# A change to a kernel

A Trainium2 kernel in raw Bass. Each change is traced through the code before it is run; then its result is given, and at the end why.

## The inputs

The reference program's inputs, by name, type and shape:

~~~text
x: float32 [50000, 128]
src: int32 [25000]
dst: int32 [25000]
edge_attr_128: float32 [25000, 128]
edge_type_1001: int32 [25000]
edge_weight: float32 [25000]
L0_gnn_W_self: float32 [2, 128, 128]
L0_gnn_b_self: float32 [2, 128]
L0_gnn_W_neigh: float32 [2, 128, 128]
L0_gnn_b_neigh: float32 [2, 128]
L0_gnn_layer_bias: float32 [2, 128]
L0_gnn_W_agg: float32 [128, 128]
L0_gnn_b_agg: float32 [128]
L1_gnn_W_lin: float32 [128, 128]
L1_gnn_b_lin: float32 [128]
L1_gnn_W_msg: float32 [128, 128]
L1_gnn_b_msg: float32 [128]
L1_gnn_W_upd: float32 [256, 128]
L1_gnn_b_upd: float32 [128]
L2_gnn_W1: float32 [256, 256]
L2_gnn_b1: float32 [256]
L2_gnn_ln_g: float32 [256]
L2_gnn_ln_b: float32 [256]
L2_gnn_W2: float32 [256, 128]
L2_gnn_b2: float32 [128]
L3_gnn_rel_emb: float32 [1001, 128]
L3_gnn_W1: float32 [128, 128]
L3_gnn_W2: float32 [128, 128]
L3_gnn_ln1_g: float32 [128]
L3_gnn_ln1_b: float32 [128]
L3_gnn_ln2_g: float32 [128]
L3_gnn_ln2_b: float32 [128]
~~~

## The kernel

This version passes the check below. Parts that the changes do not touch are left out, as marked.

~~~python
from contextlib import ExitStack
import concourse.bass as bass
from concourse import mybir
F32 = mybir.dt.float32
F16 = mybir.dt.float16
BF16 = mybir.dt.bfloat16
I32 = mybir.dt.int32
U16 = mybir.dt.uint16
ALU = mybir.AluOpType
ACT = mybir.ActivationFunctionType
AX_X = mybir.AxisListType.X
PE_ENGINE = mybir.EngineType.PE
ACT_ENGINE = mybir.EngineType.Activation
POOL_ENGINE = mybir.EngineType.Pool
P = 128
D = 128
N = 50000
E = 25000
NREL = 1001
HID = 256
K = 4
ROWS = K * P
GROUPS = -(-N // ROWS)
LAST_NODES = (N - (GROUPS - 1) * ROWS) // K
XROWS = GROUPS * ROWS
TILES = -(-E // P)
FULL_PARTS = E // TILES
REST = E - FULL_PARTS * TILES
BATCHES = TILES // K
STEPS = GROUPS + TILES - 1
FOURS = -(-STEPS // K)
CHUNKS = 7
PARTS_AT = (0, 13, 25, 37, BATCHES)
MEMBERS = TILES + K * PARTS_AT[2]
# ... lines 35 to 41 stand in the diff
NEED = 104
EVAC = 4
ROW_RING = 8
FIELDS = 8
RECORD = {"dst": FIELDS + D, "src": FIELDS}
SRC, DST, WEIGHT, TYPE, EDGE, DKEY, SKEY = range(7)
SLOPE = 0.2
EPS = 1e-5
BOTH = 4
SETTLE = None
IN_RANGE = "the table is built on the chip from counts of tiles and groups, which bound it"
def pipeline(engine, n, unroll, stages):
    ahead = min(item[1] for item in stages if item)
    stages = [item and (item[0], item[1] - ahead) for item in stages]
    lag_max = max(item[1] for item in stages if item)
    def step(j, u):
        for item in stages:
            if item is SETTLE:
                engine.drain()
                continue
            stage, lag = item
            slot = (u - lag) % unroll
            q = j + (u - lag - slot) // unroll
            i = q * unroll + slot
            if not isinstance(i, int) or 0 <= i < n:
                stage(i, q, slot)
    for t in range(n + lag_max):
        step(t // unroll, t % unroll)
def up_to(n, stage):
    def held(i, q, slot):
        if not isinstance(i, int) or i < n:
            stage(i, q, slot)
    return held
def later(i, behind):
    return not isinstance(i, int) or i >= behind
def program(nc, t, out):
    ctx = ExitStack()
    with ctx:
        def sb(name, shape, dt=F32):
            return ctx.enter_context(nc.sbuf_tensor(name, shape, dt))
        def sem(name):
            return ctx.enter_context(nc.semaphore(name))
        def dram(name, shape, dt=F32):
            return nc.dram_tensor(name, shape, dt).ap()
        x1_d, xa_d, xc_d, x5_d = (dram(f"nodes_{n}", (XROWS, D)) for n in ("l0", "a", "c", "l3"))
# ... lines 87 to 97 left out
        node_of = sb("node_of", [P, ROWS], F16)
        iota_t = sb("iota_t", [P, STEPS + 3])
# ... lines 100 to 134 left out
        place = {"src": sb("place_src", [P, TILES], I32)}
        sorted_by = {"dst": sb("sorted_by_dst", [P, TILES, FIELDS], I32)}
        node_at = {n: sb(f"node_at_{n}", [P, STEPS]) for n in ("dst", "src")}
# ... lines 138 to 143 left out
        group_at = {"src": sb("group_at_src", [P, STEPS + 3])}
        pick0 = {"src": sb("pick0_src", [P, STEPS])}
        pick1 = {"src": sb("pick1_src", [TILES - P, STEPS])}
# ... lines 147 to 169 left out
        past = front("past", [GROUPS, STEPS + 3], BF16)
        past_ring = front("past_ring", [GROUPS, 56], BF16)
        tile_at = front("tile_at", [P, STEPS + 3])
        tab_i = front("tab_i", [1, 4, STEPS + 3], I32)
        place["dst"] = front("place_dst", [P, TILES], I32)
        group_at["dst"] = front("group_at_dst", [P, STEPS + 3])
        pick0["dst"] = front("pick0_dst", [P, STEPS])
        pick1["dst"] = front("pick1_dst", [TILES - P, STEPS])
# ... lines 178 to 185 left out
        rel_sq = front("rel_sq", [91, 11, D])
        front.at = turned
        linked = front("linked_row", [GROUPS, ROWS], BF16)
        front.at = turned
        degree = front("degree", [GROUPS, ROWS])
        inverse = front("inverse", [GROUPS, ROWS])
        remain = front("remain", [GROUPS, ROWS])
        rel_ss = front("rel_ss", [91, 11])
        rel_nm = front("rel_nm", [91, 11])
        ones = front("ones", [P, P])
        below_p = front("below_p", [P, P])
        upto_p = front("upto_p", [P, P])
        iota_e = front("iota_e", [P, TILES])
        pad = front("pad", [P, TILES])
        src_i = front("src_i", [P, TILES], I32)
        dst_i = front("dst_i", [P, TILES], I32)
        type_i = front("type_i", [P, TILES], I32)
        weight = front("weight", [P, TILES])
        key_i = front("key_i", [P, TILES], I32)
        part_i = front("part_i", [P, TILES], I32)
        bin_f = front("bin_f", [P, TILES])
        low_f = {n: front(f"low_{n}", [P, TILES]) for n in ("dst", "src")}
        member = front("member", [P, MEMBERS, GROUPS], BF16)
        pause = front("pause", [P, 100])
        row = front("row", [P, ROW_RING, K, FIELDS + D], I32)
        counts_at = front.at
        in_eight = front("in_eight", [P, 8, GROUPS])
        counted_to, front.at = front.at, counts_at
        count = front("count", [GROUPS, ROWS])
        front.at = counted_to
        ahead = front("ahead", [P, 8, GROUPS])
        in_all = front("in_all", [P, GROUPS])
        total = front("total", [GROUPS, P])
        spot = front("spot", [P, TILES])
        spot_i = front("spot_i", [P, 28], I32)
        spot_p = front("spot_p", [P, 28], I32)
        spot_t = front("spot_t", [P, 28], I32)
        found = front("found", [P, 2, K, GROUPS])
        low_hit = front("low_hit", [P, 4, ROWS], BF16)
        parts = {n: front(f"parts_{n}", [GROUPS, 3, ROWS], BF16) for n in ("l0", "l3")}
        class Window:
            def __init__(self, name, at, ring, hits, evacs, pair):
                held = Arena(at)
                self.ring, self.hits, self.evacs, self.pair = ring, hits, evacs, pair
# ... lines 230 to 243 stand in the diff
        rel = late("rel", [P, 4, K, D])
        dot4 = late("dot4", [P, 2, K])
        node = Arena(base)
        xin = node("xin", [P, 8, K, D])
        sums = node("sums", [P, 8, ROWS])
        overlaid = node.at
        inv3 = node("inv3", [3, 8, ROWS], BF16)
        xres = node("xres", [P, 4, K, D])
        node.at = overlaid
        inv_all = node("inv_all", [P, 8, ROWS])
        sums2 = node("sums2", [P, 4, ROWS])
        loaded_to = node.at
        xT = node("xT", [P, 4, ROWS])
        nT = node("nT", [P, 4, ROWS])
        res = node("res", [P, 4, K, D])
        xout = node("xout", [P, 4, K, D])
        shared = node.at
        x2T = node("x2T", [P, 2, ROWS])
        above = node("above", [P, 2, ROWS])
        below = node("below", [P, 2, ROWS])
        aff = node("aff", [P, 8, K, D])
        node.at = shared
        xb = node("xb", [P, 8, K, D])
        xbT = node("xbT", [P, 2, ROWS])
        res_b = node("res_b", [P, 4, K, D])
        hid = node("hid", [P, 4, K, HID])
        hidT = node("hidT", [P, 2, 2, ROWS])
        rel_get = node("rel_get", [P, 4, K, D])
        ps = ctx.enter_context(nc.psum_tensor("ps", [P, 8, ROWS], F32))
        products_d3 = ps[:, 0:4, :].rearrange("p b (k d) -> p b k d", k=K)
        s_const = sem("s_const")
        s_cdve = sem("s_cdve")
        s_win = sem("s_win")
        s_rel_in = sem("s_rel_in")
        s_dst = sem("s_dst")
        s_eload = sem("s_eload")
        s_bpart = sem("s_bpart")
        s_brow = sem("s_brow")
        s_comb = sem("s_comb")
        s_bm = sem("s_bm")
        s_relok = sem("s_relok")
        s_relsq = sem("s_relsq")
        s_relss = sem("s_relss")
        s_relnm = sem("s_relnm")
# ... lines 288 to 324 left out
        WINDOWS = {"l0a": ("dst", SRC, t["x"], "weight"), "l0b": ("dst", SRC, x1_d, "weight"),
                   "l1": ("src", DST, xa_d, "plain"),
                   "l3a": ("dst", SRC, xc_d, "rel"), "l3b": ("dst", SRC, x5_d, "rel")}
        BUFFERS = {name: paired if name == "l0a" else single for name in WINDOWS}
        def edge_totals(name):
            w = BUFFERS[name]
            rel_loads = 16 * (WINDOWS[name][3] == "rel")
            made = {"hit": STEPS, "msg": BATCHES, "zero": GROUPS, "step": STEPS, "out": GROUPS * (1 + w.pair), "free": BATCHES * w.pair,
                    "refl": BATCHES * (rel_loads > 0)}
            for b in range(w.ring // K):
                made[f"got{b}"] = 64 * len(range(b, BATCHES, w.ring // K))
            for b in range(4):
                made[f"side{b}"] = (rel_loads + 16 * w.pair) * len(range(b, BATCHES, 4))
            for b in range(w.evacs):
                made[f"st{b}"] = 16 * (1 + w.pair) * len(range(b, GROUPS, w.evacs))
            return made
        PHASES = ("d0", "d1", "d2", "d3a", "d3b")
        def node_totals(phase):
            front, late_a, late_b = {"d0": (3, 0, 0), "d1": (3, 1, 0), "d2": (4, 1, 0),
                                     "d3a": (2, 1, 0), "d3b": (2, 1, 1)}[phase]
            used = {"d0": "tx xT add iv nT mm below act",
                    "d1": "root0 tx xT add iv nT mm act x2 y res var rstd norm",
                    "d2": "root0 tx xT nT mm res var rstd xb txb xbT hm hc hst root1 hrs hn th hT ob o res2 o2 root2 rstd2 norm",
# ... lines 348 to 361 left out
        def counts(kind, totals):
            made = {}
            for name, total in totals.items():
                key = f"{kind}_{name}"
                if name in ("msg", "zero", "step"):
# ... lines 367 to 379 left out
        FEEDS = {"d0": "l0a", "d1": "l0b", "d2": "l1", "d3a": "l3a", "d3b": "l3b"}
        def sums_stored(engine, phase, group=None):
            w, s = BUFFERS[FEEDS[phase]], edge_s[FEEDS[phase]]
            if group is not None:
                engine.wait_ge(*s[f"st{group % w.evacs}"](16 * (1 + w.pair) * (group // w.evacs + 1)))
                return
            for slot in range(w.evacs):
                engine.wait_ge(*s[f"st{slot}"](16 * (1 + w.pair) * len(range(slot, GROUPS, w.evacs))))
        def groups_out(engine, phase, groups):
            engine.wait_ge(*edge_s[FEEDS[phase]]["out"]((1 + BUFFERS[FEEDS[phase]].pair) * groups))
# ... lines 390 to 438 left out
        def _(sp):
            def held(semaphore, value):
                sp.wait_ge(semaphore, value)
                sp.sem_inc(sp_step, 1)
            sp.wait_ge(s_cdve, 1)
            for part, ap in edge_parts("dst", dst_i):
                sp.dma_start(part, ap).then_inc(s_dst, 16)
# ... lines 446 to 448 left out
            for b in range(BATCHES):
# ... lines 450 to 453 left out
                for part, ap in attr_parts(b):
                    sp.dma_start(part, ap).then_inc(s_row[b % ROW_RING], 16)
# ... lines 456 to 480 left out
            def edges(name, n):
# ... lines 482 to 488 left out
                if BUFFERS[name].pair:
# ... lines 490 to 498 left out
            def nodes(phase, front, front_free, late, ready, dest, lag):
                s = node_s[phase]
                sp.wait_ge(*edge_s[FEEDS[phase]]["step"](BUFFERS[FEEDS[phase]].free_below(loaded_to)))
                def fetch_rows(buf, table):
                    def fetch(i, slot, semaphore):
                        p = LAST_NODES if table.shape[0] == N and isinstance(i, int) and i == GROUPS - 1 else P
                        sp.dma_start(buf[0:p, slot, :, :], table[bass.ds(i * ROWS, p * K), :].rearrange("(p k) d -> p k d", k=K))\
                          .then_inc(semaphore, 16)
                    return fetch
                def fetch_block(buf, table, count):
                    def fetch(i, slot, semaphore):
                        sp.dma_start(buf[0:count, slot, :], table[bass.ds(i * count, count), :]).then_inc(semaphore, 16)
                    return fetch
                def fetch_row_to_all(buf, table):
                    def fetch(i, slot, semaphore):
                        sp.dma_start(buf[:, slot, :], table[bass.ds(i, 1), :].rearrange("a n -> (a n)").partition_broadcast(P))\
                          .then_inc(semaphore, 16)
                    return fetch
                KINDS = {"all": fetch_row_to_all, "rows": fetch_rows, "sums": lambda buf, table: fetch_block(buf, table, P),
                         "inv": lambda buf, table: fetch_block(buf, table, 3), "link": lambda buf, table: fetch_block(buf, table, 3 * K)}
                def load(i, q, slot):
# ... lines 520 to 522 left out
                    if isinstance(i, int) and i < 8:
                        sums_stored(sp, phase, i)
                    elif isinstance(i, int) and i == 8:
                        sums_stored(sp, phase)
                    for kind, buf, table in front:
                        KINDS[kind](buf, table)(i, slot, s[f"in{slot}"].sem)
                def late_load(kind, buf, table, name, free):
                    def stage(i, q, slot):
                        if later(i, 4):
                            held(*s[free](i - 3))
                        KINDS[kind](buf, table)(i, slot % 4, s[f"{name}{slot % 4}"].sem)
                    return stage
                def store(i, q, slot):
                    held(*s[ready](i + 1))
                    p = LAST_NODES if dest is out and isinstance(i, int) and i == GROUPS - 1 else P
                    sp.dma_start(dest[bass.ds(i * ROWS, p * K), :].rearrange("(p k) d -> p k d", k=K),
# ... lines 539 to 549 left out
            nodes("d2", [("rows", xin, xa_d), ("sums", sums, sum_d["l1"]), ("all", inv_all, inv_d["l1"]), ("link", link3, linked_d)],
# ... lines 551 to 558 left out
        def _(pool):
            def held(semaphore, value):
                pool.wait_ge(semaphore, value)
                pool.sem_inc(pool_step, 1)
# ... lines 563 to 575 left out
            pool.iota(node_of[:, :], pattern=[[1, K], [K, P]], base=0, channel_multiplier=0, allow_small_or_imprecise_dtypes=True)
            pool.iota(iota_t[:, :], pattern=[[1, STEPS + 3]], base=0, channel_multiplier=0, allow_small_or_imprecise_dtypes=True)
# ... lines 578 to 580 left out
            def scatter(name, rows):
                n = SORTS.index(name)
                for b in range(BATCHES):
# ... lines 584 to 586 left out
                    for k in range(b * K, b * K + K):
                        pool.indirect_dma_start(out=rec_d[name], out_offset=bass.IndirectOffsetOnAxis(ap=place[name][:, k:k + 1], axis=0),
# ... lines 589 to 614 left out
            def edges(name, n):
                stage_begin(pool, n)
                s = edge_s[name]
                by, field, table, kind = WINDOWS[name]
                ring = BUFFERS[name].ring
                for b in range(BATCHES):
                    if b >= ring // K:
                        j = b - ring // K
                        if j % 4 == 0:
                            _, free = nc.values_load_multi_w_load_instructions(
                                ring_tab[by][0:1, j:j + 4], engines=[POOL_ENGINE], min_val=1, max_val=STEPS + 1,
                                skip_runtime_bounds_check_because=IN_RANGE)
                        held(s["step"].sem, free[j % 4] & 511)
                        if BUFFERS[name].pair:
                            pool.sem_inc(s["free"].sem, 1)
                    for k in range(b * K, b * K + K):
                        pool.indirect_dma_start(out=BUFFERS[name].got[0][:, k % ring, :], out_offset=None, in_=table,
                                                in_offset=bass.IndirectOffsetOnAxis(ap=sorted_by[by][:, k, field:field + 1], axis=0))\
                            .then_inc(s[f"got{b % (ring // K)}"].sem, 16)
# ... lines 634 to 638 left out
            def join(i, q, slot):
# ... lines 640 to 643 left out
                pool.tensor_tensor(x2T[:, slot % 2, :], above[:, slot % 2, :], below[:, slot % 2, :], ALU.subtract)\
# ... lines 645 to 673 left out
            def rel_rows(half):
# ... lines 675 to 677 left out
                for k in range(2 * (half % 2), 2 * (half % 2) + 2):
                    pool.indirect_dma_start(out=rel_get[:, b % 4, k, :], out_offset=None, in_=rel_d,
                                            in_offset=bass.IndirectOffsetOnAxis(ap=sorted_by["dst"][:, b * K + k, TYPE:TYPE + 1], axis=0))\
# ... lines 681 to 684 left out
            def d2():
                hidden_root = power("d2", 1, "hst", "hrs")
                first_root = power("d2", 0, "var", "rstd")
                last_root = power("d2", 2, "o2", "rstd2")
# ... lines 689 to 709 left out
            beside("d2", ("hrs", "rstd", "rstd2"), d2)
# ... lines 711 to 718 left out
        def _(dve):
# ... lines 720 to 735 left out
            def members(name, nodes):
# ... lines 737 to 743 left out
                for c in range(4):
# ... lines 745 to 748 left out
                    dve.tensor_tensor(member[:, at:at + n, :],
                                      iota_t[:, 0:GROUPS].rearrange("p (a b) -> p a b", a=1).to_broadcast([P, n, GROUPS]),
                                      bin_f[:, lo:lo + n].rearrange("p (k a) -> p k a", a=1).to_broadcast([P, n, GROUPS]), ALU.is_equal)\
# ... lines 752 to 768 left out
            def places(name):
# ... lines 770 to 783 left out
                for i in range(BATCHES):
# ... lines 785 to 793 left out
                    if j == CHUNKS - 1:
# ... lines 795 to 802 left out
                        dve.scalar_tensor_tensor(out=place[name][:, c], in0=spot_p[:, :], scalar=float(TILES), in1=spot_t[:, :],
# ... lines 804 to 808 left out
            def counts_of(name):
# ... lines 810 to 815 left out
                dve.tensor_tensor(of[:, 1:K, :], upto[:, 1:K, :], upto[:, 0:K - 1, :], ALU.subtract)
                dve.tensor_tensor(of[:, 0, 1:P], upto[:, 0, 1:P], upto[:, K - 1, 0:P - 1], ALU.subtract)
                dve.tensor_tensor(of[:, 0, 0:1], upto[:, 0, 0:1], upto[:, K - 1, P - 1:P], ALU.add)
                dve.drain()
            def in_parts(name, plus, least):
# ... lines 821 to 829 left out
                dve.tensor_tensor(remain[:, :], inverse[:, :], parts[name][:, 0, :], ALU.subtract)
# ... lines 831 to 833 left out
                dve.tensor_tensor(parts[name][:, 2, :], remain[:, :], parts[name][:, 1, :], ALU.subtract).then_inc(s_parts, 1)
                dve.drain()
            def step_tables(name):
# ... lines 837 to 854 left out
                dve.tensor_copy(group_at[name][:, :], ps[:, 7, 0:STEPS + 3])
                dve.tensor_tensor(ring_tab[name][:, 0:BATCHES], ps[0:1, 7, STEPS + 3:STEPS + 3 + BATCHES], iota_t[0:1, K:K + TILES:K], ALU.add)
                dve.drain()
                dve.tensor_tensor(tile_at[:, :], iota_t[:, :], group_at[name][:, :], ALU.subtract)
                dve.drain()
                dve.tensor_scalar(pick0[name][:, :], tile_at[:, 0:STEPS], iota_p[:, 0:1], None, ALU.is_equal)
                dve.tensor_scalar(pick1[name][:, :], tile_at[0:TILES - P, 0:STEPS], iota_p[0:TILES - P, 1:2], None, ALU.is_equal)
# ... lines 862 to 866 left out
                dve.tensor_scalar(wait_tab[name][:, :, 1], tab_i[:, 1, K - 1:STEPS + 3:K], 1, GROUPS, ALU.add, ALU.min)
                dve.drain()
                dve.tensor_scalar(wait_tab[name][:, :, 0], tab_i[:, 3, K - 1:STEPS + 3:K], 1, BATCHES, ALU.add, ALU.min)
# ... lines 870 to 885 left out
            def nodes_of_steps(name):
                n = SORTS.index(name)
                dve.wait_ge(s_tab5, n + 1)
                dve.scalar_tensor_tensor(out=node_at[name][:, :], in0=group_at[name][:, 0:STEPS], scalar=-float(ROWS), in1=ps[:, 7, 0:STEPS],
# ... lines 890 to 912 left out
            dve.tensor_copy(brow[:, 0, BMSG:BMSG + D], ps[0:1, 0, 3 * D:4 * D])
            dve.drain()
            dve.tensor_tensor(brow[:, 0, :], brow[:, 0, :], brow[:, 1, :], ALU.add)
            dve.tensor_tensor(b_l0b[:, :], col3[:, 0:1], col3[:, 1:2], ALU.add)
            dve.drain()
            dve.tensor_tensor(brow[:, 0, :], brow[:, 0, :], brow[:, 2, :], ALU.add)
            dve.tensor_tensor(b_l0b[:, :], b_l0b[:, :], col3[:, 2:3], ALU.add)
            dve.drain()
            dve.tensor_scalar(b_below[:, :], b_l0b[:, :], -SLOPE, None, ALU.mult)
            for i in range(3):
                dve.tensor_copy(bparts[:, i, :], brow[:, i % 2, :])
                dve.drain()
                if i < 2:
                    dve.tensor_tensor(brow[:, (i + 1) % 2, :], brow[:, i % 2, :], bparts[:, i, :], ALU.subtract)
                    dve.drain()
            dve.drain().then_inc(s_bpart, 1)
            dve.wait_ge(s_relnm, 1)
            dve.tensor_scalar(rel_nm[:, :], rel_nm[:, :], 1e-6, None, ALU.max)
            dve.drain()
            dve.reciprocal(rel_ss[:, :], rel_nm[:, :])
            dve.drain()
            dve.tensor_tensor(rel_in[:, :, :], rel_in[:, :, :],
                              rel_ss[:, :].rearrange("p (r a) -> p r a", a=1).to_broadcast([91, 11, D]), ALU.mult)\
               .then_inc(s_relok, 1)
            members("src", src_i)
            places("src")
            counts_of("dst")
            in_parts("l0", 1.0, 1.0)
            in_parts("l3", 0.0, 1.0)
            step_tables("src")
            counts_of("src")
            in_parts("l1", 0.0, 1.0)
            dve.tensor_scalar(linked[:, :], count[:, :], 1.0, None, ALU.min).then_inc(s_parts, 1)
            keys_of_tiles("dst")
            nodes_of_steps("dst")
            stage_end(dve)
            def edges(name, n):
                stage_begin(dve, n)
                s = edge_s[name]
                by, field, table, kind = WINDOWS[name]
                w = BUFFERS[name]
                hit, got, HITS, RING = w.hit, w.got[0], w.hits, w.ring
                made = [0]
                def hits(upto):
# ... lines 957 to 963 stand in the diff
                    return buf[:, (b * K) % RING:(b * K) % RING + K, :]
                def upper(buf, b):
                    return buf[:, (b * K) % RING:(b * K) % RING + K, 1:2 * D:2]
                hits(32)
                for b in range(BATCHES):
                    lots = w.ring // K
                    dve.wait_ge(*s[f"got{b % lots}"](64 * (b // lots + 1)))
                    if kind == "weight":
                        dve.tensor_tensor(four(got, b), four(got, b),
                                          sorted_by[by][:, b * K:b * K + K, WEIGHT:WEIGHT + 1].bitcast(F32).to_broadcast([P, K, D]), ALU.mult)
                        dve.drain()
                    if kind == "rel":
                        dve.wait_ge(*s[f"side{b % 4}"](16 * (b // 4 + 1)))
                        for k in range(K):
                            dve.tensor_tensor_reduce(out=w.rest[0][:, (b * K + k) % RING, :], in0=got[:, (b * K + k) % RING, :], in1=rel[:, b % 4, k, :], scale=-2.0,
                                                     scalar=0.0, op0=ALU.mult, op1=ALU.add, accum_out=dot4[:, b % 2, k:k + 1])
                        dve.drain()
                        for k in range(K):
                            at = (b * K + k) % RING
                            last = dve.scalar_tensor_tensor(out=got[:, at, :], in0=rel[:, b % 4, k, :], scalar=dot4[:, b % 2, k:k + 1],
                                                            in1=got[:, at, :], op0=ALU.mult, op1=ALU.add)
                        last.then_inc(s["refl"].sem, 1)
                        dve.drain()
                    if w.pair:
                        dve.wait_ge(*s[f"side{b % 4}"](16 * (b // 4 + 1)))
                    for n in range(1 + w.pair):
# ... lines 990 to 996 stand in the diff
                if name == "l0b":
                    keys_of_tiles("src")
            def row_stats(*items, behind=1):
                def rows(n, buf, given):
                    def stage(i, q, slot):
                        for there in given:
                            dve.wait_ge(*there(i + 1))
                        for k in range(K):
                            dve.bn_stats(stat[:, n, k, :], buf[:, slot % buf.shape[1], k, :])
                    return stage
                def halves(n):
                    def stage(i, q, slot):
                        for k in range(K):
                            dve.bn_aggr(mv[:, n, slot % 4, k, :], stat[:, n, k, :])
                    return stage
                def moments(n, done):
                    def stage(i, q, slot):
                        at = slot % 4
                        dve.tensor_scalar(negmean[:, n, at, :], mv[:, n, at, :, 0:1].rearrange("p k a -> p (k a)"), -1.0, None, ALU.mult)
                        dve.tensor_scalar(vare[:, n, at, :], mv[:, n, at, :, 1:2].rearrange("p k a -> p (k a)"), EPS, None, ALU.add)\
                           .then_inc(done.sem, 1)
                    return stage
                return ([SETTLE] + [(rows(n, buf, given), lag) for lag, n, buf, done, *given in items] +
                        [(moments(n, done), lag + 1) for lag, n, buf, done, *given in items if behind] +
                        [SETTLE] + [(halves(n), lag) for lag, n, buf, done, *given in items] +
                        ([] if behind else [SETTLE] + [(moments(n, done), lag) for lag, n, buf, done, *given in items]))
            def loaded(s, q, slot, count):
                dve.wait_ge(*s[f"in{slot}"](16 * count * (q + 1)))
            def loaded_late(s, q, slot):
                dve.wait_ge(*s[f"ra{slot % 4}"](16 * (2 * q + slot // 4 + 1)))
            def rows_of(bank):
                return ps[:, bank, :].rearrange("p (k d) -> p k d", k=K)
            def average(s, bank, ready=None, front=None, banks=2):
                def stage(i, q, slot):
                    if ready:
                        dve.wait_ge(*s[ready](i + 1))
                    else:
                        loaded(s, q, slot, front)
                    dve.wait_ge(*s["iv"](i + 1))
                    if later(i, 4):
                        dve.wait_ge(*s["mm"](i - 3))
                    dve.tensor_tensor(nT[:, slot % 4, :], sums[:, slot, :], ps[:, bank + slot % banks, :], ALU.mult).then_inc(s["nT"].sem, 1)
                return stage
            def d0():
                s = node_s["d0"]
                def add_x(i, q, slot):
                    loaded(s, q, slot, 3)
                    dve.wait_ge(*s["xT"](i + 1))
                    dve.tensor_tensor(sums[:, slot, :], sums[:, slot, :], xT[:, slot % 4, :], ALU.add).then_inc(s["add"].sem, 1)
                def leaky(i, q, slot):
                    dve.wait_ge(*s["below"](i + 1))
                    if later(i, 4):
                        dve.wait_ge(*s[f"st{slot % 4}"](16 * (2 * q + slot // 4)))
                    dve.scalar_tensor_tensor(out=xout[:, slot % 4, :, :].rearrange("p k d -> p (k d)"), in0=ps[:, 4 + slot % 4, :],
                                             scalar=0.0, in1=below[:, slot % 2, :], op0=ALU.max, op1=ALU.subtract).then_inc(s["act"].sem, 1)
                pipeline(dve, GROUPS, 8, [SETTLE, (average(s, 0, "add"), 5), (add_x, 4), (leaky, 8)])
            def d1():
                s = node_s["d1"]
                def residual(i, q, slot):
                    dve.wait_ge(*s["y"](i + 1))
                    loaded_late(s, q, slot)
                    if later(i, 4):
                        dve.wait_ge(*s["norm"](i - 3))
                    dve.tensor_tensor(res[:, slot % 4, :, :], rows_of(6 + slot % 2), xres[:, slot % 4, :, :], ALU.add).then_inc(s["res"].sem, 1)
                def shifts(i, q, slot):
                    dve.wait_ge(*s["root0"](i + 1))
                    at = slot % 4
                    dve.tensor_tensor(shift[:, 0, at, :], negmean[:, 0, at, :], rstd[:, 0, at, :], ALU.mult).then_inc(s["rstd"].sem, 1)
                pipeline(dve, GROUPS, 8, [(average(s, 0, "add"), 5), (residual, 10), (shifts, 13)] + row_stats((10, 0, res, s["var"])))
                nodes_of_steps("src")
            def d2():
                s = node_s["d2"]
                def residual(i, q, slot):
                    dve.wait_ge(*s["mm"](i + 1))
                    if later(i, 4):
                        dve.wait_ge(*s["xb"](i - 3))
                    dve.scalar_tensor_tensor(out=res[:, slot % 4, :, :], in0=rows_of(0), scalar=0.0,
                                             in1=xin[:, slot, :, :], op0=ALU.max, op1=ALU.add).then_inc(s["res"].sem, 1)
                def mean(i, q, slot):
                    loaded(s, q, slot, 4)
                    if later(i, 4):
                        dve.wait_ge(*s["mm"](i - 3))
                    dve.tensor_tensor(nT[:, slot % 4, :], sums[:, slot, :], inv_all[:, slot, :], ALU.mult).then_inc(s["nT"].sem, 1)
                def hidden(i, q, slot):
                    if isinstance(i, int) and i == 0:
                        sums_stored(dve, "d2")
                    dve.wait_ge(*s["hm"](i + 1))
                    if later(i, 4):
                        dve.wait_ge(*s["th"](i - 3))
                    dve.tensor_tensor(hid[:, slot % 4, :, :], ps[:, 4:6, :].rearrange("p b (j d) -> p (b j) d", j=2),
                                      b_hid[:, :].rearrange("p (a d) -> p a d", a=1).to_broadcast([P, K, HID]), ALU.add)\
                       .then_inc(s["hc"].sem, 1)
                def hidden_norm(i, q, slot):
                    dve.wait_ge(*s["hrs"](i + 1))
                    at = slot % 4
                    for k in range(K):
                        last = dve.tensor_scalar(hid[:, at, k, :], hid[:, at, k, :], mv[:, 1, at, k, 0:1],
                                          rstd[:, 1, at, k:k + 1], ALU.subtract, ALU.mult)
                    last.then_inc(s["hn"].sem, 1)
                def last_residual(i, q, slot):
                    dve.wait_ge(*s["o"](i + 1))
                    if later(i, 4):
                        dve.wait_ge(*s["norm"](i - 3))
                    dve.scalar_tensor_tensor(out=res_b[:, slot % 4, :, :], in0=xb[:, slot, :, :], scalar=2.0,
                                             in1=rows_of(1), op0=ALU.mult, op1=ALU.add).then_inc(s["res2"].sem, 1)
                pipeline(dve, GROUPS, 8, [(last_residual, 10), (hidden, 6), (hidden_norm, 8), (residual, 2), (mean, 1)] +
                         row_stats((7, 1, hid, s["hst"]), (3, 0, res, s["var"]), (11, 2, res_b, s["o2"]), behind=0))
            def d3(phase, layer):
                s = node_s[phase]
                def add_beta(i, q, slot):
                    dve.wait_ge(*s["scaled"](i + 1))
                    a = aff[:, slot, :, :]
                    if not layer:
                        dve.tensor_tensor(a, a, b3[:, layer:layer + 1, :].to_broadcast([P, K, D]), ALU.add).then_inc(s["norm"].sem, 1)
                        return
                    dve.wait_ge(*s["shifted"](i + 1))
                    dve.tensor_tensor(a, a, rows_of(6 + slot % 2), ALU.add).then_inc(s["res2"].sem, 1)
                def first_stats(i, q, slot):
                    dve.wait_ge(*s["mm"](i + 1))
                    for k in range(K):
                        dve.bn_stats(stat[:, 0, k, :], products_d3[:, slot % 4, k, :])
                def second_stats(i, q, slot):
                    for k in range(K):
                        dve.bn_stats(stat[:, 2, k, :], aff[:, slot, k, :])
                def halves(i, q, slot):
                    for n, g in ((2, i - BOTH), (0, i)) if layer else ((0, i),):
                        if 0 <= g < GROUPS:
# ... lines 1124 to 1140 left out
            nodes(d2)
# ... lines 1142 to 1146 left out
        def _(act):
            act.wait_ge(s_cdve, 1)
            for name, tile in (("src", src_i), ("edge_type_1001", type_i), ("edge_weight", weight)):
                for part, ap in edge_parts(name, tile):
                    act.dma_start(part, ap).then_inc(s_eload, 16)
            act.dma_start(rel_in[:, :, :], t["L3_gnn_rel_emb"].rearrange("(p r) d -> p r d", r=11)).then_inc(s_rel_in, 16)
            act.wait_ge(s_const, 2)
            for n, name in enumerate(SORTS):
                act.wait_ge(s_lowf, n + 1)
                for tile in range(TILES):
# ... lines 1157 to 1159 left out
                    act.activation(low_hit[:, i % 4, :], node_of[:, :], ACT.Sign, bias=low_f[name][:, tile:tile + 1]).then_inc(s_low, 1)
            stage_end(act)
            def edges(name, n):
                stage_begin(act, n)
                s = edge_s[name]
                by = WINDOWS[name][0]
                w = BUFFERS[name]
                halves = ((0, sum_d[name]), (1, sum_d["l2"]))[0:1 + w.pair]
# ... lines 1168 to 1173 left out
                for g in range(GROUPS):
                    slot = g % w.evacs
                    if g % 4 == 0:
                        _, done = nc.values_load_multi_w_load_instructions(
                            group_tab[by][0:1, g:g + 4], engines=[ACT_ENGINE], min_val=1, max_val=STEPS,
# ... lines 1179 to 1181 left out
                    act.wait_ge(s["step"].sem, done[g % 4] & 511)
# ... lines 1183 to 1189 left out
            def norm(phase, dest, done, free, rows=None, n=0, ready="rstd", behind=0):
                rows = res if rows is None else rows
                s = node_s[phase]
                ring = dest.shape[1]
                def stage(i, q, slot):
                    at = slot % 4
                    act.wait_ge(*s[ready](i + 1 + behind))
                    if later(i, ring):
                        if free:
                            act.wait_ge(*s[free](i - ring + 1))
                        else:
                            act.wait_ge(*s[f"st{at}"](16 * (2 * q + slot // 4)))
                    for k in range(K):
                        last = act.activation(dest[:, slot % ring, k, :], rows[:, slot % rows.shape[1], k, :], ACT.Identity,
# ... lines 1204 to 1239 left out
            def d2():
                s = node_s["d2"]
# ... lines 1242 to 1258 left out
                pipeline(act, GROUPS, 8, [(silu, 9), (copy_xbT, 5), (last_bias, 9), (copy_xT(s, 2, 1), 1), (norm("d2", xb, "xb", "res2"), 4),
                                          (norm("d2", xout, "norm", None, res_b, 2, "rstd2"), 12)])
# ... lines 1261 to 1282 left out
            nodes(d2)
# ... lines 1284 to 1288 left out
        def _(pe):
# ... lines 1290 to 1324 left out
            def step_tables(name):
                n = SORTS.index(name)
                pe.wait_ge(s_tab1, n + 1)
                pe.matmul(ps[:, 7, 0:STEPS + 3], ones_bf[0:GROUPS, :], past[:, :], start=True, stop=True, skip_group_check=True)
                pe.matmul(ps[:, 7, STEPS + 3:STEPS + 3 + 56], ones_bf[0:GROUPS, :], past_ring[:, :], start=True, stop=True,
# ... lines 1330 to 1341 left out
                        pe.sem_inc(s_counted, 1)
                counting["upto"] += tiles
            def keys_of_tiles(name):
                n = SORTS.index(name)
                pe.wait_ge(s_tab3, 2 * n + 1)
                pe.transpose(ps[:, 6, 0:P], keys_s[:, 0:P], ident[:, :])
                pe.transpose(ps[0:TILES - P, 6, P:2 * P], keys_s[:, P:TILES], ident[:, :]).then_inc(s_tab4, 1)
            def nodes_of_steps(name):
                n = SORTS.index(name)
                pe.wait_ge(s_tab3, 2 * n + 2)
                pe.matmul(ps[:, 7, 0:STEPS], keys_t0[:, :], pick0[name][:, :], start=True, stop=False)
                pe.matmul(ps[:, 7, 0:STEPS], keys_t1[:, :], pick1[name][:, :], start=False, stop=True).then_inc(s_tab5, 1)
            pe.wait_ge(s_cdve, 3)
            moved("dst")
            step_tables("dst")
            pe.wait_ge(s_win, 16 * len(small_loads))
            pe.matmul(ps[:, 0, 0:D], w_linT[:, :], w_upd[:, 0, :], start=True, stop=True, skip_group_check=True)
            pe.matmul(ps[:, 0, D:2 * D], w_msgT[:, :], w_upd[:, 1, :], start=True, stop=True, skip_group_check=True)
            pe.matmul(ps[0:1, 0, 2 * D:3 * D], b_lin[:, :], w_upd[:, 0, :], start=True, stop=True, skip_group_check=True)
            pe.matmul(ps[0:1, 0, 3 * D:4 * D], b_msg[:, :], w_upd[:, 1, :], start=True, stop=True, skip_group_check=True).then_inc(s_comb, 1)
            moved("src")
            step_tables("src")
            counted(2 * TILES)
            keys_of_tiles("dst")
            nodes_of_steps("dst")
            pe.wait_ge(s_brow, 16 * (3 + 6 * K))
            stage_end(pe)
            def edges(name, n):
                stage_begin(pe, n)
                s = edge_s[name]
                by = WINDOWS[name][0]
                w = BUFFERS[name]
                steps = pair_tab if w.pair else step_tab[by]
                def numbers(q, lo, hi):
                    return nc.values_load_multi_w_load_instructions(
                        steps[0:1, q, lo:hi], engines=[PE_ENGINE], min_val=0, max_val=TILES,
                        skip_runtime_bounds_check_because=IN_RANGE)[1]
                def waits_of(q):
                    return nc.values_load_multi_w_load_instructions(
                        wait_tab[by][0:1, q:q + 2, :].rearrange("a q f -> a (q f)"), engines=[PE_ENGINE], min_val=0, max_val=TILES,
                        skip_runtime_bounds_check_because=IN_RANGE)[1]
                def products(i, slot, bank):
                    slot = nc.s_assert_within(slot, 0, w.ring - 1, skip_runtime_bounds_check_because=IN_RANGE)
                    bank = nc.s_assert_within(bank, 0, BANKS - 1, skip_runtime_bounds_check_because=IN_RANGE)
# ... lines 1386 to 1393 stand in the diff
                of = numbers(0, 0, 2 * K)
                for q in range(FOURS):
                    ready, clear = waits[2 * (q % 2):2 * (q % 2) + 2]
                    pe.wait_ge(*s["hit"](min(K * q + K, STEPS)))
                    pe.wait_ge(s["msg"].sem, ready & 63)
                    pe.wait_ge(s["zero"].sem, clear & 127)
                    for j in range(min(K, STEPS - K * q)):
                        products(K * q + j, of[j], of[K + j])
                    if q + 1 < FOURS:
                        of = numbers(q + 1, 0, 2 * K)
                        if q % 2:
                            waits = waits_of(q + 1)
                if name == "l0b":
                    keys_of_tiles("src")
            def first(i):
                return isinstance(i, int) and i == 0
            def transposes(s, phase, front):
                def stage(i, q, slot):
                    if first(i):
                        groups_out(pe, phase, GROUPS - 2)
                    pe.wait_ge(*s[f"in{slot}"](16 * front * (q + 1)))
                    if later(i, 2):
                        pe.wait_ge(*s["xT"](i - 1))
                    for k in range(K):
                        last = pe.transpose(ps[:, 2 + slot % 2, k * P:(k + 1) * P], xin[:, slot, k, :], ident[:, :])
                    last.then_inc(s["tx"].sem, 1)
                return stage
            def spread(s, bank, front, phase=None):
                def stage(i, q, slot):
                    if phase and first(i):
                        groups_out(pe, phase, GROUPS)
                    pe.wait_ge(*s[f"in{slot}"](16 * front * (q + 1)))
                    if later(i, 2):
                        pe.wait_ge(*s["nT"](i - 1))
                    pe.matmul(ps[:, bank + slot % 2, :], ones_bf[0:3, :], inv3[:, slot, :], start=True, stop=True).then_inc(s["iv"].sem, 1)
                return stage
            def bias(bank, lo, n, width):
                pe.matmul(ps[:, bank, 0:ROWS], ones_bf[:, :],
                          bias3[:, lo:lo + width].rearrange("p (a d) -> p a d", a=1).to_broadcast([P, n, width]),
                          start=True, stop=False, skip_group_check=True)
            def d0():
                s = node_s["d0"]
                def products(i, q, slot):
                    pe.wait_ge(*s["xT"](i + 1))
# ... lines 1438 to 1472 left out
            def d2():
                s = node_s["d2"]
                def turn(i, q, slot):
                    if first(i):
                        groups_out(pe, "d2", GROUPS - 2)
# ... lines 1478 to 1485 left out
                def products(i, q, slot):
                    if first(i):
                        groups_out(pe, "d2", GROUPS)
# ... lines 1489 to 1498 left out
                def turn_again(i, q, slot):
                    pe.wait_ge(*s["xb"](i + 1))
                    pe.wait_ge(*s["xT"](min(i + 4, GROUPS) if isinstance(i, int) else i + 4))
# ... lines 1502 to 1535 left out
            def d3(phase, layer):
                s = node_s[phase]
                def products(i, q, slot):
                    if first(i):
                        groups_out(pe, phase, GROUPS)
# ... lines 1541 to 1568 left out
            nodes(d2)
# ... lines 1570 to 1592 left out
~~~

## The check

Each version is built for the chip and then run in the instruction-level simulator with its race detector on. The run must end, and the outputs must be finite and agree with the reference within bounds. A version can fail by a data race, a semaphore race, a deadlock, NaN or inf, wrong values, a read of memory that it has not written, or a refusal by the build. The simulator fills memory that was never written with NaN and refuses most reads of bytes that still belong to an earlier tile.

## Change 1, to the kernel above

~~~diff
--- before.py
+++ after.py
@@ -35,7 +35,7 @@
 NO_NODE = 60000.0
 BANKS = 4
 RING = 32
-HITS = 84
+HITS = 100
 RING_PAIR = 16
 HITS_PAIR = 96
 EVAC_PAIR = 3
@@ -230,14 +230,19 @@
                 self.hit = held(f"hit{name}", [P, hits, ROWS], BF16)
                 self.got = [held(f"got{name}{n}", [P, ring, D]) for n in range(1 + pair)]
                 self.rest = [held(f"rest{name}{n}", [P, ring, D]) for n in range(1 + pair)]
-                self.tail = [held(f"tail{name}{n}", [P, ring, 2 * D], BF16) for n in range(1 + pair)]
+                self.tail = [] if not pair else [held(f"tail{name}{n}", [P, ring, 2 * D], BF16) for n in range(1 + pair)]
                 self.evac = [held(f"evac{name}{n}", [P, evacs, ROWS]) for n in range(1 + pair)]
                 self.got_hi = [buf[:, :, :].bitcast(BF16) for buf in self.got]
                 self.rest_hi = [buf[:, :, :].bitcast(BF16) for buf in self.rest]
+                self.low, self.step = ([buf[:, :, 0:D] for buf in self.tail], 1) if pair else \
+                    ([buf[:, :, 0:2 * D:2] for buf in self.rest_hi], 2)
+                self.third = self.tail if pair else self.rest_hi
                 self.hit_at, self.evac_at, self.end = at, held.at - (1 + pair) * evacs * ROWS * 4, held.at
             def free_below(self, end):
                 first, last = (base - self.hit_at) // (2 * ROWS), -(-(end - self.hit_at) // (2 * ROWS))
-                return 1 + max(i for i in range(STEPS) if first <= i % self.hits < last)
+                return 1 + max(i for i in range(STEPS) if first <= self.place(i) < last)
+            def place(self, i):
+                return (i - STEPS) % self.hits
         single = Window("", base, RING, HITS, EVAC, False)
         paired = Window("_pair", early, RING_PAIR, HITS_PAIR, EVAC_PAIR, True)
         late = Arena(single.end)
@@ -957,7 +962,7 @@
                     for i in range(made[0], min(upto, STEPS)):
                         if i >= HITS:
                             dve.wait_ge(*s["step"](i - HITS + 1))
-                        dve.tensor_scalar(hit[:, i % HITS, :], node_of[:, :], node_at[by][:, i:i + 1], None, ALU.is_equal)\
+                        dve.tensor_scalar(hit[:, w.place(i), :], node_of[:, :], node_at[by][:, i:i + 1], None, ALU.is_equal)\
                            .then_inc(s["hit"].sem, 1)
                     made[0] = max(made[0], min(upto, STEPS))
                 def four(buf, b):
@@ -990,7 +995,7 @@
                         dve.tensor_tensor(four(w.rest[n], b), four(w.got[n], b), upper(w.got_hi[n], b), ALU.subtract)
                     dve.drain()
                     for n in range(1 + w.pair):
-                        last = dve.tensor_tensor(four(w.tail[n], b)[:, :, 0:D], four(w.rest[n], b), upper(w.rest_hi[n], b), ALU.subtract)
+                        last = dve.tensor_tensor(four(w.low[n], b), four(w.rest[n], b), upper(w.rest_hi[n], b), ALU.subtract)
                     last.then_inc(s["msg"].sem, 1)
                     hits(min(32 + 18 * (b + 1), max(b * K + K + NEED - RING, b * K + HITS - 4)))
                 hits(STEPS)
@@ -1386,8 +1391,8 @@
                     for h in range(1 + w.pair):
                         into = ps[:, BANKS * h:BANKS * h + BANKS, :][:, bass.ds(bank, 1), :].rearrange("p a n -> p (a n)")
                         for part in (w.got_hi[h][:, bass.ds(slot, 1), 1:2 * D:2], w.rest_hi[h][:, bass.ds(slot, 1), 1:2 * D:2],
-                                     w.tail[h][:, bass.ds(slot, 1), 0:D]):
-                            last = pe.matmul(into, part.rearrange("p a d -> p (a d)"), w.hit[:, i % w.hits, :], start=False, stop=False,
+                                     w.third[h][:, bass.ds(slot, 1), 0:D * w.step:w.step]):
+                            last = pe.matmul(into, part.rearrange("p a d -> p (a d)"), w.hit[:, w.place(i), :], start=False, stop=False,
                                              skip_group_check=True)
                     last.then_inc(s["step"].sem, 1)
                 waits = waits_of(0)
~~~

### Trace

1. The hunks.
   - `HITS` goes from 84 to 100.
   - The single window drops `tail`. New names are `low`, `third` and `step`. The low bf16 part now lives in the even halves of `rest`.
   - `free_below` now searches `place(i) = (i - STEPS) % hits`, for both windows.
   - DVE `hits` writes slot `place(i)`.
   - The second DVE subtraction, which makes the third part, writes `low[n]`.
   - PE reads `third[h]` and `hit[place(i)]`.

2. Sizes. GROUPS is 98, TILES 196, BATCHES 49 and STEPS 293.
   - Per partition the old single window is 84·1024 + 3·16384 + 8192 = 143360 bytes.
   - The new one is 100·1024 + 2·16384 + 8192 = 143360 bytes.
   - `single.end` and the evac offset 135168 do not move, so no space is added. `got` now starts at 102400 instead of 86016.

3. Does the new mapping keep one slot per live step?
   - For 100 hits, `place(0)` = 7, `place(92)` = 99, `place(93)` = 0 and `place(292)` = 99.
   - Steps i and i−100 share a slot. DVE waits `step(i - HITS + 1)`, so i=100 waits for one finished step, which is step 0, the other user of slot 7.
   - In the pair, `place(0)` = 91 and `place(96)` = 91, with the same wait of one.
   - Writer and reader use one function. Closed.

4. Can DVE stall in `hits` against PE?
   - After batch b the bound is `b*K + HITS - 4` = 4b+96. Its last i is 4b+95, which waits for 4b−4 finished steps.
   - PE can reach step 4b+4 with the b+1 messages already given, because step i needs a tile no higher than i.
   - The other direction is the gather of batch b+1, which frees tiles up to 4b−25. Their last step is at most 4b+72, and rounded to fours that needs 4b+76 hits; 4b+96 covers it.
   - The cap 32+18(b+1) is 176 at b=7, just before the first gated gather, that of batch 8. No cycle here.

5. Is the in-place third part right?
   - The first subtraction leaves r in `rest`. After `dve.drain()` the second reads fp32 word j and its high half, and writes bf16 to element 2j, the low half of word j.
   - Input and output advance over the same words. The fp32 input rules out 2x_1P, and two tensor inputs rule out the 2-port modes, so no second port runs ahead in the way the Trainium skill's VectorE page warns of.
   - The high half stays `upper(r)`, and PE reads exactly `1:256:2` and `0:256:2`. The three parts are those of before.
   - SBUF takes 2-byte writes at 2-byte addresses, and the strided operand has the form of the existing `1:2*D:2` reads. Legal, with values unchanged.

6. Does `rest` get reused too early?
   - The "rel" scratch and the two subtractions write it after the `got` wait. That DMA follows pool's wait on `step`, which the last of a step's matmuls increments.
   - TensorE matmuls complete in program order, so all three reads are over. For the pair, `tail` is kept, with `step` = 1 and `0:D`. Closed.

7. Which node buffers lie over the hit ring? From `base`:
   - `xin` 0–16384, `sums` to 32768, `inv_all` to 49152, `sums2` to 57344 (`loaded_to`);
   - `xT` to 65536, `nT` to 73728, `res` to 81920, `xout` to 90112 (`shared`).
   - So the loads cover single slots 0–55, `xT` 56–63 and `nT` 64–71.

8. What does SP wait for before loading?
   - Old mapping: step 292 sat at 292 % 84 = 40, inside 0–55, so `free_below(loaded_to)` was 293, the whole window.
   - New mapping: slot 55 was last used by 292−44 = 248, so the value is 249.
   - The loads touch only slots 0–55, whose last reads are by step 248 or earlier. The loads themselves are safe.
   - Anything that relied on the loads to learn that the window was over has now lost that.

9. Who writes beyond slot 55 early?
   - `xT` follows PE transposes. These follow all 293 window steps in PE's own program order, so their increment covers every read of the hit ring. So no read of slots 56–63 is still open when `xT` is written.
   - `xb`, `above` and `below` follow products. In d2 and d3 the printed products wait `groups_out(GROUPS)`.
   - `hid` has `sums_stored(dve, "d2")` for the evac bytes.

10. d2's `mean` is different. It does `loaded(s, q, slot, 4)`, skips the `mm` wait for i<4, and writes `nT[:, slot % 4, :]`.
   - For i=0 that is bytes 65536–67583, hit slots 64 and 65.
   - The last l1 users are steps 292−35 = 257 and 258, read by PE as `w.hit[:, w.place(i), :]`.
   - Its lag of 1 against `residual`'s 2 puts it in the first DVE trip, before any wait on `mm`.

11. Does anything else tell DVE that steps 257 and 258 are done?
   - The `in0` value of 64 comes from SP loads behind step 249 and the store of group 0.
   - The last `hits(STEPS)` waits for step 193 (292−100+1).
   - The last `got` wait follows pool's wait for tile 163 to be free, about step 163+82, near 246 for evenly spread edges.
   - None of these reaches 258. The next trip's `residual(0)` waits `mm`, which is behind `groups_out(GROUPS)`, so only `mean(0)` is exposed.
   - Before the change, `in0` implied 293 steps and ordered it.
   - DVE's node wrapper and `stage_begin` are left out. The explicit `groups_out` and `sums_stored` waits inside the phases suggest that no full barrier stands there, but that is not printed.

12. Other phases. d0 and d1 `average` need `iv`, and `spread` has a `GROUPS` wait when `phase` is passed. Those calls are left out. d0 sits on the pair, whose offset from `early` is also left out, so nothing is concluded there.

13. Weighing. Space, ring arithmetic, progress and the split itself hold. The fault that the printed lines show is DVE's first `nT` write in d2 against PE's reads of hit slots 64 and 65, ordered only up to step 249. The forecast is a data race, tempered by the unseen wrapper of the DVE node phases.

Verdict before the run: it fails with a data race (chance of passing: 42 in 100).

### Result

The version failed with a data race.

~~~text
RaceCondition: Single-core race (core 0)
WRITE(nT_131) without proper synchronization with prior op READ(hit_109) which is PE instruction #6581, but this WRITE is only synchronized with PE instructions through #6554.
Prior Instruction I-84538 :  PE Matmult out=[dt.float32@ps_set:R[PE_tmp_84528][[4096, 128], [1, 512]]] in=[dt.bfloat16@hit_109_set+32768:[[51200, 128], [1, 512]], dt.bfloat16@rest0_111_set:R[PE_tmp_84536][[8192, 128], [2, 128]]] start_tensor_calc=False stop_tensor_calc=False tile_size=(128, 128) tile_position=(0, 0)  update:S[e_step2]++1
Current Instruction I-24779 : DVE TensorTensor wait:S[n_in0]>=1312 out=[dt.float32@nT_131_set:[[2048, 128], [1, 512]]] in=[dt.float32@sums_125_set:[[4096, 128], [1, 512]], dt.float32@inv_all_128_set:[[4096, 128], [1, 512]]] op=AluOpType.mult  update:S[n_nT]++1
~~~

## Trying a fix

Steps 10 and 11 found it: `nT_131` is `mean(0)`'s write, offset 32768 is hit slot 64, and PE #6581 lies 27 matmuls, nine steps, past #6554, as 257 does past 248. `mean(0)` needs a wait covering the window, which `groups_out` gives without restoring `free_below`.

~~~diff
--- before.py
+++ after.py
@@ -1079,4 +1079,6 @@
                                              in1=xin[:, slot, :, :], op0=ALU.max, op1=ALU.add).then_inc(s["res"].sem, 1)
                 def mean(i, q, slot):
+                    if isinstance(i, int) and i == 0:
+                        groups_out(dve, "d2", GROUPS)
                     loaded(s, q, slot, 4)
                     if later(i, 4):
~~~

ACT takes the last group out only behind its steps, so DVE's first `nT` write should follow steps 257 and 258, and later trips inherit the order. PE's d2 `products` already waits for the same count, which needs no d2 work from DVE, so no cycle appears. No space moves. The main risk is a similar early writer in the left-out parts of d2 or d3, hidden until now; the repair itself looks sound. Chance of passing: 80 in 100.

The patched version passed the check.

The run confirms that DVE's wait for all 98 groups orders its `nT` writes and that no cycle arises. It was not run on a chip. The patch cures the fault and keeps the whole change. It waits longer than `mean(0)` strictly needs, so that one multiplication no longer overlaps the window's last steps. That `out` stands behind a group's steps rests partly on left-out ACT lines. The run showed no other early writer.

## Why change 1 failed

The rule comes from the code and the message: an overlay write by a compute instruction needs a wait, or behind a reader on its own engine an explicit drain, that covers the last reader of its own bytes, not only of the bytes that its input was loaded into. Before the change, step 292 sat in a slot under the loads, so `in0` ordered DVE behind the whole window through that mapping.

The Trainium skill's overview says that engines run in parallel and synchronise only through semaphores, so a chip could overwrite one-hot data still being read. Whether it would on a given run is not shown.

The trace in hindsight. The verdict was right: steps 8, 10 and 11 decided it, and they hold. Step 11 rested partly on a guess, since DVE's node wrapper and `stage_begin` are left out; the message settles that nothing there orders this write. The 193 and 249 in steps 11 and 13 are counts of finished steps, so the last steps they cover are 192 and 248. The last point of step 9 is wrong about the bytes: by the printed sizes `hid` ends at 135168, where the evac buffers begin, so it lies over `rest`, and it is `hidT` that lies over the evac buffers; the verdict does not turn on it. Step 12 left d0 open and d1 partly so. The patched version adds only the wait in `mean`, so the simulator objects to neither phase.

To carry over. When a change remaps ring slots and a wait count is derived from which slots an overlay covers, recompute the count and check every later write into the remaining slots, since a wait that used to cover the whole window may now cover only the loaded part.
